# A change to a kernel

A Trainium2 kernel in raw Bass. Each change is traced through the code before it is run; then its result is given, and at the end why.

## The inputs

From the reference program:

~~~python
kernel_name = 'mk_flamingo_gated_d1_seqx_r2_437b8b'
~~~

The reference program's inputs, by name, type and shape:

~~~text
x: float32 [8, 1024, 512]
ctx_768: float32 [8, 1024, 384]
g_xattn: float32 [1]
g_ffn: float32 [1]
L0_xattn_Wq: float32 [512, 512]
L0_xattn_Wk: float32 [384, 512]
L0_xattn_Wv: float32 [384, 512]
L0_xattn_Wo: float32 [512, 512]
L0_xattn_bo: float32 [512]
L0_ffn_Wq: float32 [512, 512]
L0_ffn_bq: float32 [512]
L0_ffn_Wk: float32 [512, 512]
L0_ffn_bk: float32 [512]
L0_ffn_Wv: float32 [512, 512]
L0_ffn_bv: float32 [512]
L0_ffn_Wp: float32 [512, 512]
L0_ffn_bp: float32 [512]
L0_ffn_Wr: float32 [15, 512]
L0_ffn_br: float32 [15]
L0_ffn_Ws: float32 [2, 512]
L0_ffn_bs: float32 [2]
L0_ffn_temperature: float32 [16, 1, 1]
L0_ffn_query_embedding: float32 [16, 1, 32]
~~~

## The kernel

This version passes the check below. Parts that the changes do not touch are left out, as marked.

~~~python
from contextlib import ExitStack
import concourse.bass as bass
from concourse import mybir
F32 = mybir.dt.float32
F32R = mybir.dt.float32r
ACT = mybir.ActivationFunctionType
ALU = mybir.AluOpType
AX = mybir.AxisListType
B, N, DM, DC = 8, 1024, 512, 384
P = 128
TT = N // P
HALF = N // 2
NG = DM // P
STEPS = 2 * TT
EPS = 1e-5
NE = 15
GC = 18
SH = 16
TOPK = 3
class Phase:
    def __init__(self, ffn):
        self.ffn = ffn
        self.D = 32 if ffn else 64
        self.G = P // self.D
        self.PAIRS = self.G // 2
        self.KC = (DM if ffn else DC) // P
        self.W = 4 if ffn else 0
        self.SCALE = float(self.D) ** -0.5
        self.SLOTS = 2 if ffn else 4
        self.MROW = 96 if ffn else 64
        self.NP = 10 if ffn else 8
        self.ADDER = ["dve", "pool", "pool", "pool"] if ffn else ["pool", "dve"]
        self.MX0 = 2
        self.SUM = 32 if ffn else 64
    def q_copies(self):
        return [("hi", 0, 0), ("lo", 32, 0), ("hi", 64, 0)] if self.ffn else [("hi", 0, 0), ("lo", 64, 0), ("hi", 0, 1)]
    def k_copies(self):
        return [("hi", 0, 1), ("hi", 32, 1), ("lo", 64, 1)] if self.ffn else [("hi", 0, 2), ("hi", 64, 2), ("lo", 0, 3)]
    def max_operands(self):
        return (0, 1, 96) if self.ffn else (0, 2, 128)
    def score_passes(self):
        return [(1, 0)] if self.ffn else [(2, 0), (3, 1)]
    def m_stack(self):
        return 0 if self.ffn else 1
    def one_stack(self):
        return 1 if self.ffn else 3
def maxima(ph, g):
    return [("mx", g, e, t, j) for e in range(ph.G) for t in range(TT) for j in range(2)]
def chunks(ph, kind):
    return ph.KC if kind == "pk" else NG
def projected(ph, g, kind):
    s = []
    for n in range(2):
        s += [(kind, g, n, c) for c in range(chunks(ph, kind))]
        if kind == "pk":
            s += [("pkl", g, n)]
        elif ph.ffn:
            s += [("ss", g, n), ("s2", g, n), ("s3", g, n)]
        else:
            s += [("pql", g, n)]
    return s
def normalised(ph):
    gap = lambda n: [None] * n
    s = [("xl", 2)] if ph.ffn else [("xl", 0)] + gap(4) + [("cx", 0)] + gap(3) + [("xl", 1)] + gap(5) + [("cx", 1)] + gap(2) + [("xl", 2)]
    s += gap(5)
    for n in range(2):
        s += [("ln", n), None, None, ("l2", n), None]
        for k in range(NG):
            s += [("tr", n, k), ("trl", n, k)]
        if n == 0:
            s += [("xl", 3)] + gap(5)
    return s
def spread(slots, items, first, last):
    for i, it in enumerate(items):
        if it:
            slots[first + i * (last - first) // len(items)].append(it)
def schedule(ph, this, following):
    if not this:
        s = [("wl", 0)] + [it for it in normalised(ph) if it] + projected(ph, 0, "pq") + projected(ph, 0, "pk")
        return s + [("sd", 0), ("wl", 1)] + maxima(ph, 0) + [("nm", 0), ("mt", 0), ("ml", 0), ("md", 0)]
    s = [("wv", 0)]
    slots = [[] for _ in range(TT)]
    spread(slots, projected(ph, 1, "pq") + projected(ph, 1, "pk"), 0, TT - 1)
    for t in range(TT):
        s += slots[t] + [("vp", t)]
    s += [("wo", 0), ("sd", 1), ("wl", 2)]
    per = ph.G + 1
    tail = []
    s += [("S", 0, e) for e in range(ph.G)]
    for g in range(NG):
        slots = [[] for _ in range(per * STEPS)]
        if g + 1 < NG:
            spread(slots, maxima(ph, g + 1), ph.MX0 * per, (STEPS - 2) * per - 1)
            slots[(STEPS - 2) * per] += [("nm", g + 1), ("mt", g + 1), ("ml", g + 1), ("md", g + 1)]
        if g + 2 < NG:
            spread(slots, projected(ph, g + 2, "pq") + projected(ph, g + 2, "pk"), 5 * per, (STEPS - 1) * per)
            slots[-1] += [("wl", (g + 3) % NG)] if g + 3 < NG or following else []
        elif g == 2 and following:
            spread(slots, normalised(ph), 0, (STEPS - 1) * per)
        elif g == 3 and following:
            spread(slots, projected(ph, 0, "pq") + projected(ph, 0, "pk"), 0, 6 * per)
            slots[6 * per] += [("sd", 0), ("wl", 1)]
            m = maxima(ph, 0)
            now = len(m) * 3 // 4
            spread(slots, m[:now], 8 * per, STEPS * per)
            tail = m[now:] + [("nm", 0), ("mt", 0), ("ml", 0), ("md", 0)]
        for st in range(STEPS):
            T = g * STEPS + st
            for e in range(ph.G):
                if T + 1 < NG * STEPS:
                    s += [("S", T + 1, e)]
                s += slots[st * per + e]
            h = T // TT - 1
            s += [("ad", T), ("PV", T)]
            behind = slots[st * per + ph.G]
            if T % TT == 0 and h >= 0:
                s += [("sm", h // 2, h % 2)] + behind[:1] + [("ev", h // 2, h % 2)] + behind[1:]
            else:
                s += behind
        if g + 2 < NG:
            s += [("sd", g + 2)]
    first, second = range(TT // 2), range(TT // 2, TT)
    last_sum = [("sm", NG - 1, 1), ("ev", NG - 1, 1)]
    share = -(-len(tail) // (TT + 2))
    some = lambda: [tail.pop(0) for _ in range(min(share, len(tail)))]
    s += [("xr", 0)]
    if ph.ffn:
        for part in (first, second):
            for t in part:
                s += [("hs", t, 0)] + some() + [("gt", t)]
            if part == first:
                s += some() + last_sum + some()
        s += tail + [("hs", t, 1) for t in first] + [("gm", 0)]
        for t in range(TT):
            s += [("xb", t), ("op", t)] + ([("hs", t + 4, 1)] if t + 4 < TT else [])
    else:
        for part in (first, second):
            for t in part:
                s += [("hs", t, 1)] + some() + [("xb", t), ("op", t)]
            if part == first:
                s += some() + last_sum + some()
        s += tail
    return s
class Order:
    def __init__(self, ph, items):
# ... lines 146 to 152 left out
        self.bank, self.before, self.full, self.first, emptied = {}, {}, {}, {}, {}
        last, used = [None] * 3, [-3, -2, -1]
        for at, it in enumerate(items):
# ... lines 156 to 172 left out
        for at, it in enumerate(items):
# ... lines 174 to 178 left out
        for unit, prior in self.before.items():
            assert prior is None or where[prior] < self.first[unit]
    @staticmethod
    def unit(it):
        return ("gt",) if it[0] == "gt" else it[:3] if it[0] in ("pq", "pk") else it
    def nth(self, it, by, same=lambda x: True):
        if it not in self.pos or self.pos[it] > self.pos[by]:
            return 0
        return [x for x in self.items if x[0] == it[0] and same(x)].index(it) + 1
    def so_far(self, kind, by, same=lambda x: True):
        return sum(1 for x in self.items[:self.pos[by]] if x[0] == kind and same(x))
def split_weights(nc, weights, w_split):
    GROUP = 4
    with ExitStack() as ctx:
        sb = lambda name, shape, dt: ctx.enter_context(nc.sbuf_tensor(name, shape, dt))
        sem = lambda name: ctx.enter_context(nc.semaphore(name))
        raw = sb("w_raw", [P, GROUP, NG, DM], F32)
        hi = sb("w_hi", [P, GROUP, NG, DM], F32R)
        lo = sb("w_lo", [P, GROUP, NG, DM], F32R)
# ... lines 198 to 201 left out
        with nc.Fori(0, 8 // GROUP) as turn:
            at = bass.ds(turn, 1)
            with nc.Block() as block:
                @block.sync
                def _(sp):
                    for i in range(GROUP):
                        sp.dma_start(raw[:, i], source[:, at, i].rearrange("p a k c -> p (a k) c")).then_inc(raw_in[i], 16)
                    for i in range(GROUP):
                        for part, (src, ok) in enumerate(((hi, hi_ok), (lo, lo_ok))):
                            sp.wait_ge(ok, i + 1)
                            for g in range(NG):
                                sp.dma_start(target[:, at, i, part, g].rearrange("p a (k c) -> p (a k) c", k=NG),
                                             src[:, i, :, g * P:(g + 1) * P].bitcast(F32)).then_inc(out_ok, 16)
                    sp.wait_ge(out_ok, GROUP * 2 * NG * 16)
                @block.scalar
                def _(act):
                    for i in range(GROUP):
                        act.wait_ge(raw_in[i], 16)
                        act.activation(hi[:, i], raw[:, i], ACT.Copy).then_inc(hi_ok, 1)
                @block.vector
                def _(dve):
                    for i in range(GROUP):
                        dve.wait_ge(raw_in[i], 16)
                        dve.wait_ge(hi_ok, i + 1)
                        dve.tensor_tensor(lo[:, i], raw[:, i], hi[:, i].bitcast(F32), ALU.subtract).then_inc(lo_ok, 1)
            for s in raw_in + [hi_ok, lo_ok, out_ok]:
                nc.sync.sem_clear(s)
            nc.all_engine_barrier()
def attention_phase(nc, ph, x_in, ctxT, w_split, bias_row, gate_scalar, x_out, small):
    ffn, D, G, KC = ph.ffn, ph.D, ph.G, ph.KC
    NCOPY = 6 * 16
    HALVES = 2 * NG
    pre = "f_" if ffn else "x_"
    with ExitStack() as ctx:
        sb = lambda name, shape, dt=F32: ctx.enter_context(nc.sbuf_tensor(pre + name, shape, dt))
        made = []
        def sem(name, cleared=True):
            s = ctx.enter_context(nc.semaphore(pre + name))
            if cleared:
                made.append(s)
            return s
# ... lines 243 to 254 left out
        cq = {h: sb(f"cq_{h}", [P, N], F32R) for h in ("hi", "lo")}
        ck = {h: sb(f"ck_{h}", [P, N], F32R) for h in ("hi", "lo")}
# ... lines 257 to 259 left out
        NACC = 2 * G
# ... lines 261 to 263 left out
        nm = sb("nm", [P, G * TT])
# ... lines 265 to 291 left out
        acc = ctx.enter_context(nc.psum_tensor(pre + "acc", [P, 2, HALF], F32))
        scores = ctx.enter_context(nc.psum_tensor(pre + "scores", [P, 3, HALF], F32))
        aux = ctx.enter_context(nc.psum_tensor(pre + "aux", [P, 3, HALF], F32))
        def split_slot(t):
            c = cq if t % 4 < 2 else ck
            return [c[half][:, t % 2 * HALF:(t % 2 + 1) * HALF].rearrange("p (g c) -> p g c", g=NG) for half in ("hi", "lo")]
        def outputs(t):
            first = t // (TT // 2)
            pieces = vh[:, 0:HALVES, :].rearrange("p (g n) c -> p g n c", n=2)
            return pieces[:, :, first, t % (TT // 2) * P:(t % (TT // 2) + 1) * P]
        def exp_buffer(T, e):
            if T % TT == 0:
                return added[:, (T // TT % 2) * G + e, :], None
            m = (T - T // TT - 1) * G + e
            prior = None
            if m >= ph.NP:
                s, head = divmod(m - ph.NP, G)
                prior = (s + s // (TT - 1) + 1, head)
            return probs[:, m % ph.NP, :], prior
        def adds(T, e):
            mine = [h for h in range(G) if ph.ADDER[h] == ph.ADDER[e]]
            return (T - T // TT - 1) * len(mine) + mine.index(e) + 1
        c_in, c_ms, c_act, c_dve = (sem(n, False) for n in ("c_in", "c_ms", "c_act", "c_dve"))
        c_abs, c_pool = sem("c_abs", False), sem("c_pool", False)
        n_const = 2 + (2 + 3 + 1 + G if ffn else 0)
        def clear_stacks(eng, link, par):
            for e in range(G):
                for slot in (ph.m_stack(), ph.one_stack()):
                    link(eng.memset(stack[ph.MROW:P, par, e * ph.SLOTS + slot, :].bitcast(F32), 0.0))
                link(eng.memset(stack[ph.MROW:ph.MROW + 1, par, e * ph.SLOTS + ph.one_stack(), :].bitcast(F32), 1.0))
        with nc.Block() as block:
            @block.sync
            def _(sp):
                sp.dma_start(tg[:], gate_scalar.partition_broadcast(P)).then_inc(c_in, 16)
                sp.dma_start(bo[:], bias_row.partition_broadcast(P)).then_inc(c_in, 16)
                if ffn:
                    sp.dma_start(bv[:], small["bv"].partition_broadcast(P)).then_inc(c_in, 16)
                    sp.dma_start(bg[:], small["bg"].partition_broadcast(P)).then_inc(c_in, 16)
                    for dst, name in ((bq, "bq"), (bk, "bk"), (emb, "emb")):
                        sp.dma_start(dst[:], small[name]).then_inc(c_in, 16)
                    sp.dma_start(wg[:], small["wg"].rearrange("(k p) c -> p k c", p=P)).then_inc(c_in, 16)
                    for e in range(G):
                        sp.dma_start(tau[e * D:(e + 1) * D, :], small["temp"][e].partition_broadcast(D)).then_inc(c_in, 16)
            @block.gpsimd
            def _(pool):
                pool.memset(ident[:], 0.0).then_inc(c_ms, 1)
                pool.memset(ones[:], 1.0).then_inc(c_ms, 1)
                pool.wait_ge(c_ms, 2)
                pool.affine_select(out=ident[:], in_=ident[:], compare_op=ALU.not_equal, fill=1.0, base=0,
                                   pattern=[[-1, P]], channel_multiplier=1).then_inc(c_ms, 1)
                pool.wait_ge(c_ms, 3)
                done = [0]
                def link(ins):
                    done[0] += 1
                    ins.then_inc(c_pool, 1)
                    pool.wait_ge(c_pool, done[0])
                clear_stacks(pool, link, 1)
            @block.vector
            def _(dve):
                done = [0]
                def link(ins):
                    done[0] += 1
                    ins.then_inc(c_dve, 1)
                    dve.wait_ge(c_dve, done[0])
                clear_stacks(dve, link, 0)
                if ffn:
                    link(dve.memset(blk[:], 0.0))
                    for e in range(G):
                        link(dve.memset(blk[e * D:(e + 1) * D, e * D:(e + 1) * D], 1.0))
                dve.wait_ge(c_act, 1)
                link(dve.tensor_scalar(bo[:], bo[:], tg[:, 0:1], None, ALU.mult))
                if ffn:
                    link(dve.tensor_scalar(tmp[:, 0], tau[:], -1.0, None, ALU.mult))
                    dve.tensor_tensor(tmp[:, 0], tau[:], tmp[:, 0], ALU.min).then_inc(c_abs, 1)
                    dve.wait_ge(c_act, 3)
                    link(dve.tensor_scalar(tau[:], tau[:], 0.0, None, ALU.max))
                    link(dve.tensor_tensor(tau[:], tau[:], tmp[:, 2], ALU.add))
                    link(dve.tensor_tensor(et[:], emb[:], tau[:], ALU.mult))
                    link(dve.tensor_copy(wg_hi[:], wg[:]))
                    link(dve.tensor_tensor(wg_lo[:], wg[:], wg_hi[:].bitcast(F32), ALU.subtract))
            @block.scalar
            def _(act):
                act.wait_ge(c_in, 16 * n_const)
                act.activation(tg[:], tg[:], ACT.Tanh).then_inc(c_act, 1)
                act.preload_act_table_set("natural_log_exp_and_others")
                if ffn:
                    act.wait_ge(c_abs, 1)
                    act.activation(tmp[:, 1], tmp[:, 0], ACT.Exp).then_inc(c_act, 1)
                    act.wait_ge(c_act, 2)
                    act.activation(tmp[:, 2], tmp[:, 1], ACT.Ln, bias=1.0).then_inc(c_act, 1)
        xs_loaded = [sem(f"xs_loaded{i}") for i in range(4)]
        x_again = [sem(f"x_again{i}") for i in range(TT)]
        stored = [sem(f"stored{i}") for i in range(TT)]
        w_loaded, wv_loaded, wo_loaded = sem("w_loaded"), sem("wv_loaded"), sem("wo_loaded")
        stacked = [[sem(f"stacked{i}_{e}") for e in range(G)] for i in range(2)]
        m_stacked = [sem(f"m_stacked{i}") for i in range(2)]
        ctx_hi_ok, ctx_lo_ok = sem("ctx_hi_ok"), sem("ctx_lo_ok")
        normed = sem("normed")
        rstd_in, rstd_ok = sem("rstd_in"), sem("rstd_ok")
        aux_full = sem("aux_full")
        emptied = {"act": sem("emptied_by_act"), "dve": sem("emptied_by_dve")}
        hi_ok = sem("hi_ok")
        sq_ok, y_ok, qn_ok, qs_ok, qlo_ok = (sem(n) for n in ("sq_ok", "y_ok", "qn_ok", "qs_ok", "qlo_ok"))
        nm_ok = sem("nm_ok")
        scored, probs_ok, weighed = sem("scored"), sem("probs_ok"), sem("weighed")
        added_ok = {"dve": sem("added_by_dve"), "pool": sem("added_by_pool")}
        rinv_ok, out_ok = sem("rinv_ok"), sem("out_ok")
        h_hi_ok, h_lo_ok, biased = sem("h_hi_ok"), [sem("h_lo_for_gates"), sem("h_lo_for_output")], sem("biased")
        gated = sem("gated")
        gates_in, gates_exp = sem("gates_in"), sem("gates_exp")
        act_chain, dve_chain = sem("act_chain"), sem("dve_chain")
        def turn(sched, x_this, out_this, x_next, ctx_next):
            o = Order(ph, sched)
            MAKES_HI = ("tr", "pk") if ffn else ("tr", "pk", "pq")
            hi_units = [u for u in o.full if u[0] in MAKES_HI]
            q_units = [u for u in o.full if u[0] == "pq"]
            ends = lambda it: it[0] not in ("pq", "pk") or it[3] == chunks(ph, it[0]) - 1
            mine = lambda g: lambda x: x[1] % 2 == g % 2
            def wait_full(eng, unit):
                eng.wait_ge(aux_full, o.full[unit])
            def wait_emptied(eng, unit):
                who, n = o.drained[unit]
                eng.wait_ge(emptied[who], n)
            def wait_stacked(eng, g, e, by):
                n = o.nth(("sd", g), by, mine(g))
                if n:
                    eng.wait_ge(stacked[g % 2][e], NCOPY * n)
            def wait_copies_left(eng, by):
                before = [x for x in sched[:o.pos[by]] if x[0] == "sd"]
                if before:
                    for e in range(G):
                        wait_stacked(eng, before[-1][1], e, by)
            with nc.Block() as block:
                @block.sync
                def _(sp):
                    for it in sched:
# ... lines 428 to 448 left out
                        elif kind in ("wv", "wo"):
                            if kind == "wo":
                                wait_full(sp, ("vp", TT - 1))
                            w, done = (ph.W + 2, wv_loaded) if kind == "wv" else (ph.W + 3, wo_loaded)
                            for part in range(2):
                                sp.dma_start(wvo[:, part].bitcast(F32), w_split[w, part].rearrange("g p k c -> p k g c")).then_inc(done, 16)
                        elif kind == "sd":
# ... lines 456 to 458 left out
                            if ffn:
                                sp.wait_ge(qlo_ok, q_units.index(("pq", g, 1)) + 1)
                            else:
                                wait_emptied(sp, ("pq", g, 1))
                            wait_emptied(sp, ("pk", g, 1))
                            for e in range(G):
                                for src, copies in ((cq, ph.q_copies()), (ck, ph.k_copies())):
                                    for half, row, slot in copies:
                                        sp.dma_start(stack[row:row + D, g % 2, e * ph.SLOTS + slot, :].bitcast(F32),
                                                     src[half][e * D:(e + 1) * D, :].bitcast(F32)).then_inc(stacked[g % 2][e], 16)
                        elif kind == "md":
                            wait_emptied(sp, ("mt", g))
                            for e in range(G):
                                dst = stack[ph.MROW:ph.MROW + 1, g % 2, e * ph.SLOTS + ph.m_stack(), :]
# ... lines 473 to 479 left out
                        elif kind == "op":
# ... lines 481 to 483 left out
                            if t < TT // 2:
                                sp.wait_ge(stored[t], 16)
                                sp.dma_start(xs[:, t, :], x_this.rearrange("a (t p) d -> p (a t) d", p=P)[:, t + TT // 2, :]).then_inc(x_again[t + TT // 2], 16)
                    sp.wait_ge(w_loaded, 64 * sum(x[0] == "wl" for x in sched))
                    for i in range(2):
                        rows = sum(x[0] == "md" and x[1] % 2 == i for x in sched)
                        if rows:
                            sp.wait_ge(m_stacked[i], G * 16 * rows)
                    if x_this is not None:
                        for t in range(TT // 2, TT):
                            sp.wait_ge(stored[t], 16)
                def add(eng, name, T):
                    for e in range(G):
                        if ph.ADDER[e] != name:
                            continue
                        onto, _ = exp_buffer(T - T % TT, e)
                        eng.wait_ge(probs_ok, T * G + e + 1)
                        if T % TT == 1:
                            eng.wait_ge(weighed, T)
                        else:
                            eng.wait_ge(added_ok[name], adds(T - 1, e))
                        eng.tensor_tensor(onto, onto, exp_buffer(T, e)[0], ALU.add).then_inc(added_ok[name], 1)
                def split_lo(eng, t, r):
                    hi, lo = split_slot(t)
                    eng.wait_ge(h_hi_ok, t + 1 + (TT * r if ffn else 0))
                    eng.tensor_tensor(lo, outputs(t), hi.bitcast(F32), ALU.subtract).then_inc(h_lo_ok[r], 1)
                @block.gpsimd
                def _(pool):
                    for it in sched:
                        kind = it[0]
                        if kind == "cx":
                            for k in range(2 * it[1], min(2 * it[1] + 2, KC)):
                                pool.wait_ge(ctx_hi_ok, k + 1)
                                pool.tensor_tensor(kv_lo[:, k, :], raw[:, k % 2, :], kv_hi[:, k, :].bitcast(F32), ALU.subtract).then_inc(ctx_lo_ok, 1)
                        elif kind == "s3":
                            _, g, n = it
                            pool.wait_ge(qs_ok, 2 * q_units.index(("pq", g, n)) + 2)
                            q = slice(n * HALF, (n + 1) * HALF)
                            pool.tensor_tensor(cq["lo"][:, q], qy[:, n], cq["hi"][:, q].bitcast(F32), ALU.subtract).then_inc(qlo_ok, 1)
                        elif kind == "ad" and it[1] % TT:
                            add(pool, "pool", it[1])
                        elif kind == "hs" and it[2] == 0:
                            split_lo(pool, it[1], 0)
                        elif kind == "xb":
                            t = it[1]
                            pool.wait_ge(x_again[t], 16)
                            pool.tensor_tensor(xs[:, t % (TT // 2), :], xs[:, t % (TT // 2), :], bo[:], ALU.add).then_inc(biased, 1)
                @block.tensor
                def _(pe):
                    def bank(it):
                        unit = o.unit(it)
                        if o.before[unit] and o.first[unit] == o.pos[it]:
                            wait_emptied(pe, o.before[unit])
                        return aux[:, o.bank[unit], :]
                    def product(out, lhs, rhs, tiles, whole):
                        for k in tiles:
                            for i, (a, c) in enumerate(((0, 0), (0, 1), (1, 0))):
                                ins = pe.matmul(out, lhs(a, k), rhs(c, k), start=k == 0 and i == 0, stop=k == whole - 1 and i == 2)
                        return ins
                    xT, kvT = (xT_hi, xT_lo), (kv_hi, kv_lo)
                    def wait_source(keys):
                        if keys and not ffn:
                            if made_context:
                                pe.wait_ge(ctx_lo_ok, KC)
                        elif made_x:
                            wait_emptied(pe, ("tr", 1, NG - 1))
                    made_context = made_x = False
                    for it in sched:
# ... lines 552 to 554 left out
                        elif kind == "tr":
                            _, n, k = it
                            made_x = (n, k) == (1, NG - 1)
                            pe.wait_ge(normed, n + 1)
                            out = bank(it)
                            for i in range(TT // 2):
                                ins = pe.transpose(out[:, i * P:(i + 1) * P], xs[:, i, k * P:(k + 1) * P], ident[:])
                            ins.then_inc(aux_full, 1)
                        elif kind in ("pq", "pk"):
                            _, g, n, c0 = it
                            what = int(kind == "pk")
                            if c0 == 0:
                                loads = o.nth(("wl", g), it)
                                if loads:
                                    pe.wait_ge(w_loaded, 64 * loads)
                                wait_source(what)
                            src = kvT if what else xT
# ... lines 572 to 575 left out
                        elif kind == "ss":
                            _, g, n = it
                            out = bank(it)
                            pe.wait_ge(sq_ok, q_units.index(("pq", g, n)) + 1)
                            pe.matmul(out, blk[:], sq[:, n], start=True, stop=True).then_inc(aux_full, 1)
                        elif kind == "vp":
                            t = it[1]
                            pe.wait_ge(wv_loaded, 32)
                            r = slice(t * P, (t + 1) * P)
                            product(bank(it), lambda a, k: kvT[a][:, k, r], lambda c, k: wvo[:, c, k].rearrange("p g c -> p (g c)"),
                                    range(KC), KC).then_inc(aux_full, 1)
                        elif kind == "mx":
                            _, g, e, t, j = it
                            qs, ks, rows = ph.max_operands()
                            out = bank(it)
                            wait_stacked(pe, g, e, it)
                            pe.matmul(out, stack[0:rows, g % 2, e * ph.SLOTS + qs, t * P:(t + 1) * P],
                                      stack[0:rows, g % 2, e * ph.SLOTS + ks, j * HALF:(j + 1) * HALF],
                                      start=True, stop=True).then_inc(aux_full, 1)
                        elif kind == "mt":
                            g = it[1]
                            out = bank(it)
                            pe.wait_ge(nm_ok, o.nth(("nm", g), it))
                            pe.transpose(out[0:G * TT, 0:P], nm[:], ident[:]).then_inc(aux_full, 1)
                        elif kind == "S":
                            _, T, e = it
                            g, s = divmod(T, STEPS)
                            n, jt = divmod(s, TT)
                            if s == 0 and e == 0 and o.nth(("md", g), it, mine(g)):
                                pe.wait_ge(m_stacked[g % 2], G * 16 * o.nth(("md", g), it, mine(g)))
                            u = T * G + e
                            if u >= 3:
                                pe.wait_ge(probs_ok, u - 2)
                            passes = ph.score_passes()
                            for a, (ks, qs) in enumerate(passes):
                                ins = pe.matmul(scores[:, u % 3, :], stack[:, g % 2, e * ph.SLOTS + ks, jt * P:(jt + 1) * P],
                                                stack[:, g % 2, e * ph.SLOTS + qs, n * HALF:(n + 1) * HALF],
                                                start=a == 0, stop=a == len(passes) - 1)
                            ins.then_inc(scored, 1)
                        elif kind == "PV":
                            T = it[1]
                            h, jt = divmod(T, TT)
                            g = h // 2
                            pe.wait_ge(probs_ok, (T + 1) * G)
                            if T == 0:
                                wait_emptied(pe, ("vp", TT - 1))
                            if jt == 0 and h >= 2:
                                pe.wait_ge(out_ok, h - 1)
                            for e in range(G):
                                ins = pe.matmul(acc[e * D:(e + 1) * D, h % 2, :], v[:, g, jt * P + e * D:jt * P + (e + 1) * D],
                                                exp_buffer(T, e)[0], start=jt == 0, stop=jt == TT - 1)
                            ins.then_inc(weighed, 1)
                        elif kind == "sm":
                            _, g, n = it
                            h = 2 * g + n
                            out = bank(it)
                            for name in ("dve", "pool"):
                                top_head = max(e for e in range(G) if ph.ADDER[e] == name)
                                pe.wait_ge(added_ok[name], adds(h * TT + TT - 1, top_head))
                            for e in range(G):
                                ins = pe.matmul(out[e * D:(e + 1) * D, :], ones[:], added[:, h % 2 * G + e, :], start=True, stop=True)
                            ins.then_inc(aux_full, 1)
                        elif kind == "gt":
                            t = it[1]
                            out = bank(it)
                            hi_lo = split_slot(t)
                            pe.wait_ge(h_lo_ok[0], t + 1)
                            ins = product(out[:, t * GC:(t + 1) * GC], lambda a, k: hi_lo[a][:, k, :], lambda c, k: (wg_hi, wg_lo)[c][:, k, :], range(NG), NG)
                            ins.then_inc(gated if t < TT - 1 else aux_full, 1)
                        elif kind == "op":
                            t = it[1]
                            out = bank(it)
                            hi_lo = split_slot(t)
                            pe.wait_ge(wo_loaded, 32)
                            pe.wait_ge(h_lo_ok[1], t + 1)
                            product(out, lambda a, k: hi_lo[a][:, k, :], lambda c, k: wvo[:, c, k].rearrange("p g c -> p (g c)"),
                                    range(NG), NG).then_inc(aux_full, 1)
                @block.scalar
                def _(act):
                    chain = [0]
                    def link(ins):
                        chain[0] += 1
                        ins.then_inc(act_chain, 1)
                        act.wait_ge(act_chain, chain[0])
                    def full(unit):
                        wait_full(act, unit)
                        return aux[:, o.bank[unit], :]
                    for it in sched:
                        kind = it[0]
                        if kind == "cx":
                            act.wait_ge(xs_loaded[it[1]], 16)
                            if it[1] == 0 and ("pk", NG - 1, 1) in o.full:
                                wait_full(act, ("pk", NG - 1, 1))
                            for k in range(2 * it[1], min(2 * it[1] + 2, KC)):
                                act.activation(kv_hi[:, k, :], raw[:, k % 2, :], ACT.Copy).then_inc(ctx_hi_ok, 1)
# ... lines 671 to 676 left out
                        elif kind == "tr":
                            _, n, k = it
                            act.activation(xT_hi[:, k, n * HALF:(n + 1) * HALF], full(it), ACT.Copy).then_inc(hi_ok, 1)
                        elif kind in MAKES_HI and ends(it):
                            _, g, n, _ = it
                            if n == 0:
                                wait_copies_left(act, it)
                            src = full(it[:3])
                            dst = (cq if kind == "pq" else ck)["hi"][:, n * HALF:(n + 1) * HALF]
                            if ffn:
                                act.activation(dst, src, ACT.Identity, bias=bk[:, g:g + 1]).then_inc(hi_ok, 1)
# ... lines 688 to 705 left out
                        elif kind == "s3":
# ... lines 707 to 711 left out
                            if n == 0:
                                wait_copies_left(act, it)
                            act.activation(cq["hi"][:, n * HALF:(n + 1) * HALF], qy[:, n], ACT.Copy).then_inc(qs_ok, 1)
                        elif kind == "vp" and not ffn:
                            t = it[1]
# ... lines 717 to 739 left out
                        elif kind == "hs":
# ... lines 741 to 747 left out
                            elif 4 <= i < TT + 4 and ffn:
                                if i - 4 < TT - 1:
                                    act.wait_ge(gated, i - 3)
                                else:
                                    wait_full(act, ("gt",))
                            act.activation(split_slot(t)[0], outputs(t), ACT.Copy).then_inc(h_hi_ok, 1)
                        elif kind == "gm":
                            act.wait_ge(gates_in, 1)
                            act.activation(eg[:], lg[:], ACT.Exp).then_inc(gates_exp, 1)
                @block.vector
                def _(dve):
                    chain = [0]
                    def link(ins):
                        chain[0] += 1
                        ins.then_inc(dve_chain, 1)
                        dve.wait_ge(dve_chain, chain[0])
                    def full(unit):
                        wait_full(dve, unit)
                        return aux[:, o.bank[unit], :]
                    def newton(y, x, y2, out):
                        link(dve.scalar_tensor_tensor(y2, y2, -0.5, x, ALU.mult, ALU.mult))
                        return dve.scalar_tensor_tensor(out, y2, 1.5, y, ALU.add, ALU.mult)
                    for it in sched:
# ... lines 771 to 793 left out
                        elif kind == "trl":
# ... lines 795 to 798 left out
                            dve.wait_ge(hi_ok, hi_units.index(unit) + 1)
                            dve.tensor_tensor(xT_lo[:, k, q], src, xT_hi[:, k, q].bitcast(F32), ALU.subtract).then_inc(emptied["dve"], 1)
                        elif kind in ("pkl", "pql"):
                            _, g, n = it
# ... lines 803 to 807 left out
                            if ffn:
                                ins = dve.scalar_tensor_tensor(c["lo"][:, q], src, bk[:, g:g + 1], c["hi"][:, q].bitcast(F32), ALU.add, ALU.subtract)
                            else:
                                ins = dve.tensor_tensor(c["lo"][:, q], src, c["hi"][:, q].bitcast(F32), ALU.subtract)
                            ins.then_inc(emptied["dve"], 1)
                        elif kind == "s2":
                            _, g, n = it
                            unit = ("ss", g, n)
                            i = q_units.index(("pq", g, n))
                            src = full(unit)
                            dve.wait_ge(y_ok, i + 1)
                            wait_emptied(dve, ("pq", g, n))
                            dve.scalar_tensor_tensor(sq[:, n], sq[:, n], -0.5, src, ALU.mult, ALU.mult).then_inc(emptied["dve"], 1)
                            wait_emptied(dve, unit)
                            link(dve.scalar_tensor_tensor(qy[:, n], sq[:, n], 1.5, qy[:, n], ALU.add, ALU.mult))
                            dve.tensor_tensor(qb[:, n], qb[:, n], qy[:, n], ALU.mult).then_inc(qn_ok, 1)
                        elif kind == "vp" and ffn:
                            t = it[1]
                            src = full(it)
                            dve.tensor_tensor(v[:, :, t * P:(t + 1) * P], src.rearrange("p (g c) -> p g c", g=NG),
                                              bv[:].rearrange("p (g c) -> p g c", g=NG), ALU.add).then_inc(emptied["dve"], 1)
                        elif kind == "mx":
                            _, g, e, t, j = it
                            src = full(it)
                            dve.tensor_reduce(mx[:, e * TT + t, j:j + 1], src, axis=AX.X, op=ALU.max).then_inc(emptied["dve"], 1)
                        elif kind == "nm":
                            g = it[1]
                            wait_emptied(dve, ("mx", g, G - 1, TT - 1, 1))
                            dve.tensor_reduce(nm[:], mx[:], axis=AX.X, op=ALU.max, negate=True).then_inc(nm_ok, 1)
                        elif kind == "ml":
                            g = it[1]
                            src = full(("mt", g))
                            before = [x[1] for x in sched[:o.pos[it]] if x[0] == "md"]
                            if before:
                                dve.wait_ge(m_stacked[before[-1] % 2], G * 16 * o.nth(("md", before[-1]), it, mine(before[-1])))
                            dve.tensor_copy(mrow[:], src[0:G * TT, 0:P]).then_inc(emptied["dve"], 1)
                        elif kind == "ad" and it[1] % TT:
                            add(dve, "dve", it[1])
                        elif kind == "hs" and it[2] == 1:
                            split_lo(dve, it[1], 1)
                        elif kind == "ev":
                            _, g, n = it
                            h = 2 * g + n
                            src = full(("sm", g, n))
                            dve.wait_ge(rinv_ok, h + 1)
                            dve.scalar_tensor_tensor(vh[:, h, :], src, -1.0, rn[:], ALU.mult, ALU.mult).then_inc(emptied["dve"], 1)
                            wait_emptied(dve, ("sm", g, n))
                            link(dve.scalar_tensor_tensor(rn[:], vh[:, h, :], 2.0, rn[:], ALU.add, ALU.mult))
                            dve.tensor_tensor(vh[:, h, :], acc[:, h % 2, :], rn[:], ALU.mult).then_inc(out_ok, 1)
                        elif kind == "gm":
                            src = full(("gt",))
                            for t in range(TT):
                                ins = dve.tensor_tensor(lg[:, t, :], src[:, t * GC:(t + 1) * GC], bg[:], ALU.add)
                            ins.then_inc(emptied["dve"], 1)
                            wait_emptied(dve, ("gt",))
                            dve.tensor_reduce(gm[:, :, 0], lg[:, :, 0:NE], axis=AX.X, op=ALU.max)
                            link(dve.tensor_reduce(gm[:, :, 1], lg[:, :, SH:SH + 2], axis=AX.X, op=ALU.max))
                            dve.tensor_tensor(lg[:, :, 0:NE], lg[:, :, 0:NE], gm[:, :, 0:1].to_broadcast([P, TT, NE]), ALU.subtract)
                            dve.tensor_tensor(lg[:, :, SH:SH + 2], lg[:, :, SH:SH + 2], gm[:, :, 1:2].to_broadcast([P, TT, 2]), ALU.subtract).then_inc(gates_in, 1)
                            dve.wait_ge(gates_exp, 1)
                            for t in range(TT):
# ... lines 869 to 873 left out
                            dve.tensor_tensor(g1[:, 2], g1[:, 2], g1[:, 0], ALU.mult)
                            dve.tensor_tensor(sw[:, :, 0], eg[:, :, SH], g1[:, 1], ALU.mult)
                            link(dve.tensor_tensor(sw[:, :, 1], eg[:, :, SH + 1], g1[:, 1], ALU.mult))
                            link(dve.tensor_tensor(g1[:, 3], sw[:, :, 0], sw[:, :, 1], ALU.add))
                            dve.scalar_tensor_tensor(g1[:, 0], g1[:, 3], 2.0, sw[:, :, 0], ALU.mult, ALU.mult)
                            link(dve.scalar_tensor_tensor(g1[:, 1], g1[:, 2], 2.0 * TOPK, sw[:, :, 1], ALU.mult, ALU.mult))
                            link(dve.tensor_tensor(g1[:, 0], g1[:, 0], g1[:, 1], ALU.add))
                            link(dve.tensor_scalar(sc[:], g1[:, 0], tg[:, 0:1], None, ALU.mult))
                        elif kind == "op":
                            t = it[1]
                            src = full(it)
                            dve.wait_ge(biased, t + 1)
                            by = sc[:, t:t + 1] if ffn else tg[:, 0:1]
                            x = xs[:, t % (TT // 2), :]
                            dve.scalar_tensor_tensor(x, src, by, x, ALU.mult, ALU.add).then_inc(emptied["dve"], 1)
            for s in made:
                nc.sync.sem_clear(s)
            nc.all_engine_barrier()
        one = lambda a, i: None if a is None else a[i:i + 1]
        turn(schedule(ph, False, True), None, None, one(x_in, 0), one(ctxT, 0))
        x_later, ctx_later = x_in[1:B], None if ctxT is None else ctxT[1:B]
        with nc.Fori(0, B - 1) as b:
            at = bass.ds(b, 1)
            turn(schedule(ph, True, True), x_in[at], x_out[at], x_later[at], None if ctxT is None else ctx_later[at])
        turn(schedule(ph, True, False), x_in[B - 1:B], x_out[B - 1:B], None, None)
        for s in (c_in, c_ms, c_act, c_dve, c_abs, c_pool):
            nc.sync.sem_clear(s)
        nc.all_engine_barrier()
def build(nc, x, ctxT, weights, g_xattn, g_ffn, xattn_bo, bq, bk, bv, bp, wg, bg, temp, emb, out):
    w_split = nc.dram_tensor("w_split", [8, 2, NG, P, NG, P], F32).ap()
    x1 = nc.dram_tensor("x_after_xattn", [B, N, DM], F32).ap()
    split_weights(nc, weights, w_split)
    attention_phase(nc, Phase(False), x, ctxT, w_split, xattn_bo, g_xattn, x1, {})
    attention_phase(nc, Phase(True), x1, None, w_split, bp, g_ffn, out,
                    dict(bq=bq, bk=bk, bv=bv, wg=wg, bg=bg, temp=temp, emb=emb))
def kernel(**inputs):
# ... lines 910 to 930 left out
    for name, arr in arrays.items():
        arr = np.ascontiguousarray(arr)
        feed[f"in_{name}"] = arr
        args.append(nc.dram_tensor(f"in_{name}", arr.shape, mybir.dt.from_np(arr.dtype), kind="ExternalInput").ap())
    out = nc.dram_tensor("out", [B, N, DM], F32, kind="ExternalOutput").ap()
# ... lines 936 to 938 left out
~~~

## The check

Each version is built for the chip and then run in the instruction-level simulator with its race detector on. The run must end, and the outputs must be finite and agree with the reference within bounds. A version can fail by a data race, a semaphore race, a deadlock, NaN or inf, wrong values, a read of memory that it has not written, or a refusal by the build. The simulator fills memory that was never written with NaN and refuses most reads of bytes that still belong to an earlier tile. The race detector takes semaphore waits and drains, with what follows from them, as order. Queue order serves between TensorE's matmuls and transposes, except in the row-tile case below; on another engine it does not order a compute instruction's write after an earlier compute instruction's read, whatever the distance. It also counts as data races, when nothing orders them, two engines on one PSUM bank and 32-partition quadrant, reads included; two matmuls from different row tiles of one tiling mode into one bank and quadrant; and two Pool instructions in which different Q7 cores both read or both write the same 16 partitions, the cores being counted from each operand's start partition. A wait on an engine's compute instruction covers its earlier compute instructions. Most reads of SBUF or PSUM bytes last written under another tensor's name are refused, padding included.

## Change 1, to the kernel above

~~~diff
--- before.py
+++ after.py
@@ -30,7 +30,8 @@
         self.MROW = 96 if ffn else 64
         self.NP = 10 if ffn else 8
         self.ADDER = ["dve", "pool", "pool", "pool"] if ffn else ["pool", "dve"]
-        self.MX0 = 2
+        self.MX0 = 1
+        self.START = 6
         self.SUM = 32 if ffn else 64
     def q_copies(self):
         return [("hi", 0, 0), ("lo", 32, 0), ("hi", 64, 0)] if self.ffn else [("hi", 0, 0), ("lo", 64, 0), ("hi", 0, 1)]
@@ -79,30 +80,33 @@
         s = [("wl", 0)] + [it for it in normalised(ph) if it] + projected(ph, 0, "pq") + projected(ph, 0, "pk")
         return s + [("sd", 0), ("wl", 1)] + maxima(ph, 0) + [("nm", 0), ("mt", 0), ("ml", 0), ("md", 0)]
     s = [("wv", 0)]
-    slots = [[] for _ in range(TT)]
-    spread(slots, projected(ph, 1, "pq") + projected(ph, 1, "pk"), 0, TT - 1)
-    for t in range(TT):
-        s += slots[t] + [("vp", t)]
-    s += [("wo", 0), ("sd", 1), ("wl", 2)]
     per = ph.G + 1
     tail = []
+    start = projected(ph, 1, "pq") + projected(ph, 1, "pk")
+    s += start[:ph.START] + [("vp", 0)]
     s += [("S", 0, e) for e in range(ph.G)]
     for g in range(NG):
         slots = [[] for _ in range(per * STEPS)]
+        if g == 0:
+            spread(slots, start[ph.START:], 0, 2 * per)
+            slots[2 * per] += [("sd", 1), ("wl", 2)]
+            for t in range(1, TT):
+                slots[(t - 1) * per + 1] += [("vp", t)]
+            slots[(TT - 1) * per] += [("wo", 0)]
         if g + 1 < NG:
-            spread(slots, maxima(ph, g + 1), ph.MX0 * per, (STEPS - 2) * per - 1)
-            slots[(STEPS - 2) * per] += [("nm", g + 1), ("mt", g + 1), ("ml", g + 1), ("md", g + 1)]
+            spread(slots, maxima(ph, g + 1), (4 if g == 0 else ph.MX0) * per, STEPS * per - per)
+            slots[STEPS * per - per] += [("nm", g + 1), ("mt", g + 1), ("ml", g + 1), ("md", g + 1)]
         if g + 2 < NG:
-            spread(slots, projected(ph, g + 2, "pq") + projected(ph, g + 2, "pk"), 5 * per, (STEPS - 1) * per)
+            spread(slots, projected(ph, g + 2, "pq") + projected(ph, g + 2, "pk"), (7 if g == 0 else 3) * per, STEPS * per - 2)
             slots[-1] += [("wl", (g + 3) % NG)] if g + 3 < NG or following else []
         elif g == 2 and following:
-            spread(slots, normalised(ph), 0, (STEPS - 1) * per)
+            spread(slots, normalised(ph), 0, STEPS * per)
         elif g == 3 and following:
-            spread(slots, projected(ph, 0, "pq") + projected(ph, 0, "pk"), 0, 6 * per)
-            slots[6 * per] += [("sd", 0), ("wl", 1)]
+            spread(slots, projected(ph, 0, "pq") + projected(ph, 0, "pk"), 0, 4 * per)
+            slots[4 * per] += [("sd", 0), ("wl", 1)]
             m = maxima(ph, 0)
-            now = len(m) * 3 // 4
-            spread(slots, m[:now], 8 * per, STEPS * per)
+            now = len(m) * 7 // 8
+            spread(slots, m[:now], 6 * per, STEPS * per)
             tail = m[now:] + [("nm", 0), ("mt", 0), ("ml", 0), ("md", 0)]
         for st in range(STEPS):
             T = g * STEPS + st
@@ -396,7 +400,7 @@
         scored, probs_ok, weighed = sem("scored"), sem("probs_ok"), sem("weighed")
         added_ok = {"dve": sem("added_by_dve"), "pool": sem("added_by_pool")}
         rinv_ok, out_ok = sem("rinv_ok"), sem("out_ok")
-        h_hi_ok, h_lo_ok, biased = sem("h_hi_ok"), [sem("h_lo_for_gates"), sem("h_lo_for_output")], sem("biased")
+        h_hi_ok, h_lo_ok, biased = sem("h_hi_ok"), {"dve": sem("h_lo_by_dve"), "pool": sem("h_lo_by_pool")}, sem("biased")
         gated = sem("gated")
         gates_in, gates_exp = sem("gates_in"), sem("gates_exp")
         act_chain, dve_chain = sem("act_chain"), sem("dve_chain")
@@ -503,10 +507,12 @@
                         else:
                             eng.wait_ge(added_ok[name], adds(T - 1, e))
                         eng.tensor_tensor(onto, onto, exp_buffer(T, e)[0], ALU.add).then_inc(added_ok[name], 1)
+                def lo_by(t, r):
+                    return "pool" if r == 0 and t >= TT // 2 else "dve"
                 def split_lo(eng, t, r):
                     hi, lo = split_slot(t)
                     eng.wait_ge(h_hi_ok, t + 1 + (TT * r if ffn else 0))
-                    eng.tensor_tensor(lo, outputs(t), hi.bitcast(F32), ALU.subtract).then_inc(h_lo_ok[r], 1)
+                    eng.tensor_tensor(lo, outputs(t), hi.bitcast(F32), ALU.subtract).then_inc(h_lo_ok[lo_by(t, r)], 1)
                 @block.gpsimd
                 def _(pool):
                     for it in sched:
@@ -522,8 +528,8 @@
                             pool.tensor_tensor(cq["lo"][:, q], qy[:, n], cq["hi"][:, q].bitcast(F32), ALU.subtract).then_inc(qlo_ok, 1)
                         elif kind == "ad" and it[1] % TT:
                             add(pool, "pool", it[1])
-                        elif kind == "hs" and it[2] == 0:
-                            split_lo(pool, it[1], 0)
+                        elif kind == "hs" and lo_by(it[1], it[2]) == "pool":
+                            split_lo(pool, it[1], it[2])
                         elif kind == "xb":
                             t = it[1]
                             pool.wait_ge(x_again[t], 16)
@@ -617,8 +623,8 @@
                             h, jt = divmod(T, TT)
                             g = h // 2
                             pe.wait_ge(probs_ok, (T + 1) * G)
-                            if T == 0:
-                                wait_emptied(pe, ("vp", TT - 1))
+                            if T < TT:
+                                wait_emptied(pe, ("vp", T))
                             if jt == 0 and h >= 2:
                                 pe.wait_ge(out_ok, h - 1)
                             for e in range(G):
@@ -639,7 +645,10 @@
                             t = it[1]
                             out = bank(it)
                             hi_lo = split_slot(t)
-                            pe.wait_ge(h_lo_ok[0], t + 1)
+                            if t < TT // 2:
+                                pe.wait_ge(h_lo_ok["dve"], t + 1)
+                            else:
+                                pe.wait_ge(h_lo_ok["pool"], t + 1 - TT // 2)
                             ins = product(out[:, t * GC:(t + 1) * GC], lambda a, k: hi_lo[a][:, k, :], lambda c, k: (wg_hi, wg_lo)[c][:, k, :], range(NG), NG)
                             ins.then_inc(gated if t < TT - 1 else aux_full, 1)
                         elif kind == "op":
@@ -647,7 +656,7 @@
                             out = bank(it)
                             hi_lo = split_slot(t)
                             pe.wait_ge(wo_loaded, 32)
-                            pe.wait_ge(h_lo_ok[1], t + 1)
+                            pe.wait_ge(h_lo_ok["dve"], t + 1 + (TT // 2 if ffn else 0))
                             product(out, lambda a, k: hi_lo[a][:, k, :], lambda c, k: wvo[:, c, k].rearrange("p g c -> p (g c)"),
                                     range(NG), NG).then_inc(aux_full, 1)
                 @block.scalar
@@ -843,8 +852,8 @@
                             dve.tensor_copy(mrow[:], src[0:G * TT, 0:P]).then_inc(emptied["dve"], 1)
                         elif kind == "ad" and it[1] % TT:
                             add(dve, "dve", it[1])
-                        elif kind == "hs" and it[2] == 1:
-                            split_lo(dve, it[1], 1)
+                        elif kind == "hs" and lo_by(it[1], it[2]) == "dve":
+                            split_lo(dve, it[1], it[2])
                         elif kind == "ev":
                             _, g, n = it
                             h = 2 * g + n
@@ -886,8 +895,8 @@
                             by = sc[:, t:t + 1] if ffn else tg[:, 0:1]
                             x = xs[:, t % (TT // 2), :]
                             dve.scalar_tensor_tensor(x, src, by, x, ALU.mult, ALU.add).then_inc(emptied["dve"], 1)
-            for s in made:
-                nc.sync.sem_clear(s)
+            for i, s in enumerate(made):
+                (nc.sync, nc.scalar, nc.vector, nc.gpsimd)[i % 4].sem_clear(s)
             nc.all_engine_barrier()
         one = lambda a, i: None if a is None else a[i:i + 1]
         turn(schedule(ph, False, True), None, None, one(x_in, 0), one(ctxT, 0))
~~~

### Trace

1. The hunks in order:
 - `MX0` goes 2→1, and `START = 6` is new.
 - `schedule`: the opening is rebuilt, so `projected(1)`, `vp 1..7`, `wo`, `sd 1` and `wl 2` move into group 0. Maxima now end at `STEPS*per - per`, and `nm/mt/ml/md` sit in that slot. The projection, `normalised` and group 3 spreads are retimed. This touches aux banks, `stack`, `wvo`, `v`, `mx` and `cq/ck`.
 - `h_lo_ok`: re-keyed from round to engine.
 - `lo_by`: hands the lo split of round 0, t<4 to DVE (buffers `cq/ck` lo).
 - gpsimd and vector `hs` branches follow `lo_by`.
 - PV waits on `("vp", T)` for T<8.
 - `gt` and `op` waits use the new counts.
 - `sem_clear`: spread over four queues.

2. Opening, x phase: G=2, per=3. `start[:6]` holds pq(1,0) c0..3, pql, and pq(1,1) c0. Then come vp 0, S(0,0) and S(0,1). In ffn the six are pq c0..3, ss and s2. vp t sits in `slots[(t-1)*per+1]`, which is step t-1, before PV t. PV 0 waits on vp 0, PV 1 on vp 1, and PV 7 on vp 7 (slot 6*per+1). For T=8, `jt`=0 and PE has already waited on all eight. `v[:, g, jt*P...]` is the very block vp jt wrote, so this closes.

3. `wo` is at slot 7*per, step 7. SP does `wait_full(sp, ("vp", TT - 1))`, and vp 7 was issued at step 6. Matmuls complete in program order, so the reads of `wvo` by vp 0..7 are finished. Closed.

4. Does `sd 1` at slot 2*per follow its projections? `spread(slots, start[ph.START:], 0, 2 * per)` puts its last item below 2*per, so yes. mx(1) starts at 4*per and waits through `wait_stacked`. Projections of group 2 start at 7*per, where `wait_copies_left` names sd 1. The bank allocator lines in `Order` are left out. The printed assert `where[prior] < self.first[unit]` is its only visible guard, and it is not guessed at further.

5. Group-end slot. `slots[STEPS * per - per] += [nm, mt, ml, md]` is index 45 for per=3, or 75 for ffn with per=5. In both that is step 15, e=0. The old index `(STEPS-2)*per` was step 14. The emission loop is:
 `if T + 1 < NG * STEPS: s += [("S", T + 1, e)]` and then `s += slots[st * per + e]`.
 At g=0, st=15, T=15 the schedule runs: S(16,0), nm 1, mt 1, ml 1, md 1, S(16,1), then PV 15. S(16,·) already belongs to group 1. Question: does S still wait for the md of its own group?

6. The wait reads `if s == 0 and e == 0 and o.nth(("md", g), it, mine(g))`. For S(16,0), g=1, s=0, e=0. `nth` returns 0 when `self.pos[it] > self.pos[by]`, and md 1 lies after S(16,0). No wait is emitted. For S(16,1) e is 1, so the condition is false and again nothing is emitted. S(17,·) has s=1, also nothing. Group 1 therefore never waits on `m_stacked[1]` on PE.

7. Could some other chain order the md DMA against S? The `md` branch has SP do `wait_emptied(sp, ("mt", g))` and then write row 64 of `stack[.., 1, e*4 + 1, :]`.
 - S(16,0) precedes mt 1 on PE, and the DMA waits on the drain of mt 1. So that read comes before the write: no race for e=0, but the row is the initial 0.0 on the first trip, or an older maximum later. The exponentials of that tile are shifted differently from the others of the same rows.
 - S(16,1) is issued after mt 1 on PE. It waits on `probs_ok`, u-2 = 31, which is an ACT count from earlier exponentials. It reads `stack[:, 1, 1*4 + qs, ...]` over all 128 partitions with passes (2,0) and (3,1). Slot 1 is `m_stack()`, and row 64 is included.
 - The DMA for e=1 writes `stack[64, 1, 5, :]`. Neither side waits for the other: the DMA waits only up to mt's drain, and PE waits on no `m_stacked`.

8. Do later waits on `m_stacked` help? `ml` on DVE waits on the previous group's md, which is md 0 of the other parity when ml 1 runs; before ml 2 it names md 1, long after S(16,1). SP's waits at the end of the block are later still. The Trainium skill's DMA page says data has landed only once the full increment of the completion semaphore has arrived. Nothing here lets PE know that. S(16,1) against the md 1 write is an unordered DMA write and PE read of SBUF. Lines 473 to 479, left out, sit on the SP side; any wait there could only delay the DMA. It would have to be on a PE count past S(16,1), or on another engine's count that follows a wait for one, to order it. Even that would leave both heads with the wrong row.

9. The same holds at T+1 = 32 and 48, and in ffn, where e=1..3 race at each boundary. The pre-loop turn is unaffected, since S is absent there. The first meeting is in the x phase, first trip of the Fori.

10. `mx` reuse: nm 1 reads `mx` and mx(2) writes it, both on DVE. mx(2) waits on PE work issued after mt 1, and mt 1 waited on `nm_ok`. Ordered.

11. `h_lo_ok`: in ffn DVE does t=0..3 of round 0 (counts 1..4), then round 1 t gives t+5. `op` waits `t + 1 + 4`, which matches. Pool does t=4..7 of round 0 and `gt` waits `t + 1 - 4`, which matches. In x only round 1 exists, with count t+1. Slot reuse: ACT's `hs` waits on `gated` i-3 before overwriting hi, and the lo writer waits on `h_hi_ok`. Closed.

12. `sem_clear` on four queues: the clears stand after the block, where one engine's clears already stood, and are followed by `nc.all_engine_barrier()`. A clear on SP needed the block end to hold back the other engines, and the same join holds back these four. Each semaphore is cleared once. Nothing found here.

13. Ranking: the lost `m_stacked` wait is certain at every boundary between groups. Its first effect is the race between the md 1 DMA and S(16,1) in the first looped turn, reported before any output is compared. The wrong shift for e=0 would surface later as wrong values. The forecast is a data race on `stack` row 64, with wrong values as the second possibility.

Verdict before the run: it fails with a data race (chance of passing: 4 in 100).

### Result

The version failed with a data race.

~~~text
RaceCondition: Single-core race (core 0)
WRITE(x_stack) without proper synchronization with prior op READ(x_stack) which is PE instruction #400, but this WRITE is only synchronized with PE instructions through #394. The current op is SDMA packets on HWDGE queue of SP (qSPDynamicHW) engines 0,1,2,3,4,5,6,7 (#120 on engine 0).
Prior Instruction I-1758 :  PE Matmult out=[dt.float32@x_scores_set+512:[[1536, 128], [1, 512]]] in=[dt.float32r@x_stack_set+9216:[[16384, 128], [1, 512]], dt.float32r@x_stack_set+11392:[[16384, 128], [1, 128]]] start_tensor_calc=False stop_tensor_calc=True tile_size=(128, 128) tile_position=(0, 0)  update:S[x_scored]++1
Current Instruction I-958 :  SP DMACopy wait:S[x_emptied_by_dve]>=42 out=[dt.float32@x_stack_set+1057792:[[16384, 1], [128, 8], [1, 128]]] in=[dt.float32@x_mrow_set:[[128, 8], [1, 1], [1, 128]]] queue=qSPDynamicHW mode=Copy oob_is_err=True cce_op=AluOpType.bypass single_packet=False ant_dge_precooked=False  update:S[x_m_stacked1]+=16
~~~

## Trying a fix

Step 6 found the lost wait; step 7 named the wrong pair. Write offset 1057792 is row 64, parity 1, e=0's slot 1. The read at 9216, with keys at 11392 (slot 3, `jt` 1), is S(17,0). `md` must precede S(16,0), so its slot moves.

~~~diff
--- before.py
+++ after.py
@@ -96,5 +96,5 @@
         if g + 1 < NG:
             spread(slots, maxima(ph, g + 1), (4 if g == 0 else ph.MX0) * per, STEPS * per - per)
-            slots[STEPS * per - per] += [("nm", g + 1), ("mt", g + 1), ("ml", g + 1), ("md", g + 1)]
+            slots[(STEPS - 1) * per - 1] += [("nm", g + 1), ("mt", g + 1), ("ml", g + 1), ("md", g + 1)]
         if g + 2 < NG:
             spread(slots, projected(ph, g + 2, "pq") + projected(ph, g + 2, "pk"), (7 if g == 0 else 3) * per, STEPS * per - 2)
~~~

Slot `(STEPS - 1) * per - 1` is emitted after PV of step 14 and before S(16,0). The spread's end is exclusive, so the last maximum falls there at the latest, ahead of `nm`. `nth` then finds `md`, and PE waits on `m_stacked` at every group boundary in both phases. Remaining risks are the aux bank order around `mt`, which rests on left-out lines, and a second fault in the retimed spreads or the DVE split. Chance of passing: 83 in 100.

The patched version passed the check.

The run confirms the cause and the forecast: it passed with `md` ahead of S(16,0), though the patched version was not run on a chip. It cures the fault. What it gives up is one slot: `nm`, `mt`, `ml` and `md` now stand just ahead of the next group's first S, no longer just behind it. Emitting `slots[st * per + e]` before S(T + 1, e) is another place, but it would move every item in the slots for e = 0 to `G` - 1 ahead of its S. No run tested the four-queue clears or the DVE split alone.

## Why change 1 failed

The deciding rule is in the code: `nth` returns 0 for an item that stands later than its reader, so the wait vanishes. The DMA page of the Trainium skill adds that only the full completion count means landed. Before the change, `slots[(STEPS - 2) * per]` put `md` ahead of the next group's first S, and PE waited. A chip would be harmed: scores would use old or mixed maxima (not run).

The trace in hindsight. The forecast before the run was right; step 6 decided it, with the `nth` result of 0.
- Step 1, "`projected(1)`": too broad. Its first six items stay in the opening, as step 2 says.
- Step 7, "no race for e=0": true of S(16,0) only. Head 0's row is read again by S(17,0), which follows mt 1 on PE. For the same reason "e=1..3" in step 9 leaves out head 0.
- Step 8, "which is md 0 of the other parity when ml 1 runs": in a looped turn md 0 stands only in `tail`, so `before` is empty and `ml` 1 has no such wait.
- Step 13, "between the md 1 DMA and S(16,1)": the reported reader is S(17,0). The S(16,1) pair is equally unordered by the code, but not reported; "the wrong pair" in the try holds only in that sense.

The patched version's run accepts the four-queue clears and the new `h_lo_ok` counts in the simulator. Step 4 left the bank allocator open; step 8 reasoned around left-out `md` lines. Step 11 called the slot reuse closed, but the printed `elif` covers only ffn and only `i` below `TT + 4`; the waits for the rest would stand in left-out lines.

To carry over. When a schedule item that fills an operand is moved and waits are computed from list position, as with `nth`, check that it still precedes the first reader in emission order; otherwise the wait vanishes. Then check every head and later tile against the write, not only the first reader.
